# Two-layer conditional residual kernel in raw Bass: folded weights, float32r hi/lo splitting, five-engine pipeline and reused SBUF

A Trainium2 kernel in raw Bass, reviewed for correctness before it was run.

## The reference

~~~python
import numpy as np
import jax
import jax.numpy as jnp
def _softmax(x, axis=-1):
    return jax.nn.softmax(x, axis=axis)
def _gelu(x):
    return jax.nn.gelu(x, approximate=True)
def _silu(x):
    return jax.nn.silu(x)
def _sigmoid(x):
    return jax.nn.sigmoid(x)
def _layernorm(x, axis=-1, eps=1e-05):
    m = jnp.mean(x, axis=axis, keepdims=True)
    v = jnp.var(x, axis=axis, keepdims=True)
    return (x - m) / jnp.sqrt(v + eps)
def _scatter_add(tgt, idx, src, axis=0):
    return tgt.at[idx].add(src)
def _segment_sum(src, seg, n):
    return jax.ops.segment_sum(src, seg, n)
kernel_name = 'mk_cond_resid_d2_seqx_r4_c8823d'
def setup_inputs(seed: int=0):
    np.random.seed(seed)
    _w = jnp.asarray
    def _rec_inputs():
        import jax
        import jax.numpy as jnp
        _rk = jax.random.key(seed)
        x = -0.000125 + 0.9999 * jax.random.normal(jax.random.fold_in(_rk, 1), (8, 256, 1024), jnp.float32)
        _lenS = 256 - jax.random.randint(jax.random.fold_in(_rk, 7), (8,), 0, max(1, 256 // 4) + 1, jnp.int32)
        _lenS2 = 256 - jax.random.randint(jax.random.fold_in(_rk, 8), (8,), 0, max(1, 256 // 4) + 1, jnp.int32)
        condB_codebook = -0.0625 + 0.715345 * jax.random.normal(jax.random.fold_in(_rk, 11), (8,), jnp.float32)
        itok_B_0_15 = jax.random.randint(jax.random.fold_in(_rk, 12), (8,), 0, 16, jnp.int32)
        return (x, condB_codebook, itok_B_0_15)
    x, condB_codebook, itok_B_0_15 = _rec_inputs()
    def _L0_cond_setup():
        import jax, jax.numpy as jnp
        import numpy as np
        GROUP = 128
        LORA_ALPHA = 32.0
        LORA_RANK = 64
        key = jax.random.key(seed)
        k1, k2, k3, k4 = jax.random.split(key, 4)
        O, I = (1024, 1024)
        x = jax.random.normal(k1, (4, 512, I), dtype=jnp.float32)
        weight = jax.random.normal(k2, (O, I), dtype=jnp.float32) * 0.02
        wg = weight.reshape(O, I // GROUP, GROUP)
        scale_log = jnp.log(jnp.clip(jnp.max(jnp.abs(wg), axis=2, keepdims=True), 1e-05))
        codebook = jnp.array([-1.0, -0.25, 0.0, 1.0], dtype=jnp.float32)
        lora_A = jax.random.normal(k3, (LORA_RANK, I), dtype=jnp.float32) * 0.02
        lora_B = jax.random.normal(k4, (O, LORA_RANK), dtype=jnp.float32) * 0.02
        return {'x': x, 'weight': weight, 'scale_log': scale_log, 'codebook': codebook, 'lora_A': lora_A, 'lora_B': lora_B}
    _L0_cond_all = _L0_cond_setup()
    _L0_cond_in = {k: v for k, v in _L0_cond_all.items() if k in ('weight', 'scale_log', 'lora_A', 'lora_B')}
    del _L0_cond_all
    def _L1_cond_setup():
        import jax, jax.numpy as jnp
        import numpy as np
        SCALING = 16.0 / 16
        key = jax.random.key(seed)
        k1, k2, k3, k4, k5 = jax.random.split(key, 5)
        B, S, D_IN, D_OUT, R, N_ADPT = (8, 512, 1024, 1024, 16, 16)
        x = jax.random.normal(k1, (B, S, D_IN), dtype=jnp.float32)
        adapter_indices = jax.random.randint(k2, (B,), 0, N_ADPT, dtype=jnp.int32)
        W = jax.random.normal(k3, (D_IN, D_OUT), dtype=jnp.float32) * 0.02
        lora_A = jax.random.normal(k4, (N_ADPT, D_IN, R), dtype=jnp.float32) * 0.02
        lora_B = jax.random.normal(k5, (N_ADPT, R, D_OUT), dtype=jnp.float32) * 0.02
        return {'x': x, 'adapter_indices': adapter_indices, 'W': W, 'lora_A': lora_A, 'lora_B': lora_B}
    _L1_cond_all = _L1_cond_setup()
    _L1_cond_in = {k: v for k, v in _L1_cond_all.items() if k in ('W', 'lora_A', 'lora_B')}
    del _L1_cond_all
    return {'x': x, 'condB_codebook': condB_codebook, 'itok_B_0_15': itok_B_0_15, 'L0_cond_weight': _L0_cond_in['weight'], 'L0_cond_scale_log': _L0_cond_in['scale_log'], 'L0_cond_lora_A': _L0_cond_in['lora_A'], 'L0_cond_lora_B': _L0_cond_in['lora_B'], 'L1_cond_W': _L1_cond_in['W'], 'L1_cond_lora_A': _L1_cond_in['lora_A'], 'L1_cond_lora_B': _L1_cond_in['lora_B']}
def reference(x, condB_codebook, itok_B_0_15, L0_cond_weight, L0_cond_scale_log, L0_cond_lora_A, L0_cond_lora_B, L1_cond_W, L1_cond_lora_A, L1_cond_lora_B):
    import jax
    import jax.numpy as jnp
    def _L0_cond_ref(x, weight, scale_log, codebook, lora_A, lora_B):
        import jax, jax.numpy as jnp
        import numpy as np
        GROUP = 128
        LORA_ALPHA = 32.0
        LORA_RANK = 64
        O, I = weight.shape
        lora_delta = lora_B @ lora_A * (LORA_ALPHA / LORA_RANK)
        cb = codebook / jnp.clip(jnp.max(jnp.abs(codebook)), 1e-08)
        scale = jnp.exp(scale_log)
        wg = (weight + lora_delta).reshape(O, I // GROUP, GROUP)
        normalized = wg / scale
        thresholds = (cb[:-1] + cb[1:]) * 0.5
        idx = jnp.searchsorted(thresholds, normalized, side='left')
        quantized = cb[idx]
        w = jax.lax.stop_gradient(quantized - normalized) + normalized
        w_q = (w * scale).reshape(O, I)
        w_eff = w_q + lora_delta
        return x @ w_eff.T
    def _L1_cond_ref(x, adapter_indices, W, lora_A, lora_B):
        import jax, jax.numpy as jnp
        import numpy as np
        SCALING = 16.0 / 16
        base_out = jnp.einsum('bsi,io->bso', x, W)
        A = lora_A[adapter_indices]
        Bm = lora_B[adapter_indices]
        xr = jnp.einsum('bsi,bir->bsr', x, A)
        lora_out = jnp.einsum('bsr,bro->bso', xr, Bm)
        return base_out + lora_out * SCALING
    x = x + _L0_cond_ref(x, L0_cond_weight, L0_cond_scale_log, condB_codebook, L0_cond_lora_A, L0_cond_lora_B)
    x = x + _L1_cond_ref(x, itok_B_0_15, L1_cond_W, L1_cond_lora_A, L1_cond_lora_B)
    return x
_drawn_inputs = setup_inputs
def setup_inputs(seed=0):
    import zlib
    import numpy as np
    out = dict(_drawn_inputs(seed))
    spreads = {}
    factors = {}
    for name, (base, spread) in spreads.items():
        noise = np.random.default_rng([zlib.crc32(name.encode()), seed]).standard_normal(out[name].shape)
        drawn = base * np.exp(spread * noise) if base else spread * noise
        out[name] = jnp.asarray(drawn.astype(out[name].dtype))
    for name, factor in factors.items():
        out[name] = (out[name] * factor).astype(out[name].dtype)
    return out
~~~

## The kernel

A first version; none has passed the check yet.

The kernel folds both residual layers into one matrix M = (I + Weff^T)(I + W1) and a per-batch low-rank factor U = (I + Weff^T)A. Each batch then needs only x·M + (x·U)·B. The quantised Weff is built in 16 steps spread over PE, ACT, DVE and GpSimd, with searchsorted expressed as seven monotone break points, Sign masks and predicated copies. Every float32r operand except `ident_r` is split into a high and a low part to keep fp32-like accuracy. Buffers of the folding phase are closed so that the batch phase can reuse their SBUF.

~~~python
import concourse.bass as bass
from concourse import mybir
from contextlib import ExitStack
P = 128
def two_layers(nc, xT, codebook, adapter, weightT, scale_log, lora0_a, lora0_bT, w1, lora1_a, lora1_b, out):
    f32, f32r, i32, u8 = mybir.dt.float32, mybir.dt.float32r, mybir.dt.int32, mybir.dt.uint8
    ALU, ACT, AX = mybir.AluOpType, mybir.ActivationFunctionType, mybir.AxisListType
    NB = xT.shape[0]
    D = w1.shape[0]
    DT = D // P
    TOK = xT.shape[2] // DT
    TT = TOK // P
    NA, _, _, R1 = lora1_a.shape
    R0 = lora0_bT.shape[0]
    G = scale_log.shape[1] // DT
    HB = D // 2
    QI = 2
    QC = QI * P
    OP = 2
    NQ = DT // QI
    NJ = DT // OP
    STEPS = NQ * NJ
    SE = OP * QC
    NL = codebook.shape[1]
    assert 2 * R0 == P and NB * R1 == P and 8 * R1 == P and OP * QC == 512 and NL == 8 and G == DT
    ctx = ExitStack()
    def sem(name):
        return ctx.enter_context(nc.semaphore(name))
    def sb(stack, name, shape, dt):
        return stack.enter_context(nc.sbuf_tensor(name, shape, dt))
    with ctx:
        m_hi = sb(ctx, "m_hi", [P, DT, D], f32r)
        m_lo = sb(ctx, "m_lo", [P, DT, D], f32r)
        u_hi = sb(ctx, "u_hi", [P, DT, NB * R1], f32r)
        u_lo = sb(ctx, "u_lo", [P, DT, NB * R1], f32r)
        one = ExitStack()
        a0_hi = sb(one, "a0_hi", [P, D], f32r)
        a0_lo = sb(one, "a0_lo", [P, D], f32r)
        b0_hl = sb(one, "b0_hl", [P, D], f32r)
        delta = sb(one, "delta", [P, 3, SE], f32)
        wraw = sb(one, "wraw", [P, 2, OP, QC], f32)
        norm = sb(one, "norm", [P, 3, SE], f32)
        quan = sb(one, "quan", [P, 3, SE], f32)
        upper = sb(one, "upper", [P, SE], f32)
        mask = sb(one, "mask", [P, 2, NL - 1, SE], u8)
        stage = sb(one, "stage", [P, 2, D], f32)
        a1_hi = sb(one, "a1_hi", [P, DT, NB * R1], f32r)
        a1_lo = sb(one, "a1_lo", [P, DT, NB * R1], f32r)
        ident = sb(one, "ident", [P, P], f32)
        ident_r = sb(one, "ident_r", [P, P], f32r)
        cbn = sb(one, "cbn", [P, NL], f32)
        cbt = sb(one, "cbt", [P, NL], f32)
        cbmax = sb(one, "cbmax", [P, 2], f32)
        thr = sb(one, "thr", [P, NL - 1], f32)
        brk = sb(one, "brk", [P, NL - 1], f32)
        negbrk = sb(one, "negbrk", [P, NL - 1], f32)
        scale = sb(one, "scale", [P, DT * G], f32)
        rscale = sb(one, "rscale", [P, DT * G], f32)
        ex = sb(one, "ex", [P, 3, DT * G], f32)
        ki = sb(one, "ki", [P, 2, DT * G], i32)
        kb = sb(one, "kb", [P, 2, DT * G], i32)
        weff_hi = sb(one, "weff_hi", [P, 2, OP, QC], f32r)
        weff_lo = sb(one, "weff_lo", [P, 2, OP, QC], f32r)
        ut = sb(one, "ut", [P, QC], f32)
        w_hi = sb(one, "w_hi", [P, DT, D], f32r)
        w_lo = sb(one, "w_lo", [P, DT, D], f32r)
        one.close()
        x_raw = sb(ctx, "x_raw", [P, 2, DT * TOK], f32)
        b_raw = sb(ctx, "b_raw", [P, D], f32)
        x_hi = sb(ctx, "x_hi", [P, 2, DT, TOK], f32r)
        x_lo = sb(ctx, "x_lo", [P, 2, DT, TOK], f32r)
        b_hl = sb(ctx, "b_hl", [P, 2, D], f32r)
        u_st = sb(ctx, "u_st", [P, 2, DT, 4, 2, R1], f32r)
        p_hl = sb(ctx, "p_hl", [P, 2, TOK], f32r)
        y = sb(ctx, "y", [P, 2, D], f32)
        acc = [ctx.enter_context(nc.psum_tensor(f"acc{i}", [P, HB], f32)) for i in range(4)]
        ps_u = ctx.enter_context(nc.psum_tensor("ps_u", [P, HB], f32))
        ps_t = ctx.enter_context(nc.psum_tensor("ps_t", [P, HB], f32))
        ps_d = [ctx.enter_context(nc.psum_tensor(f"ps_d{i}", [P, OP, QC], f32)) for i in range(2)]
        codebook_in = sem("codebook_in")
        scale_log_in = sem("scale_log_in")
        staged_in = [sem(f"staged_in{i}") for i in range(2)]
        weight_in = [sem(f"weight_in{i}") for i in range(2)]
        x_in = [sem(f"x_in{i}") for i in range(2)]
        b_in = sem("b_in")
        y_out = [sem(f"y_out{i}") for i in range(2)]
        ident_made = sem("ident_made")
        brk_ready = sem("brk_ready")
        scale_ready = sem("scale_ready")
        diag_added = sem("diag_added")
        hi_made = sem("hi_made")
        lo_made_v = sem("lo_made_v")
        lo_made_g = sem("lo_made_g")
        vchain = sem("vchain")
        gchain = sem("gchain")
        delta_mm = sem("delta_mm")
        delta_sb = sem("delta_sb")
        wsum = sem("wsum")
        norm_ready = sem("norm_ready")
        mask_ready = sem("mask_ready")
        select_done = sem("select_done")
        weff_ready = sem("weff_ready")
        weff_hi_ready = sem("weff_hi_ready")
        weff_lo_ready = sem("weff_lo_ready")
        weff_used = sem("weff_used")
        m_acc = sem("m_acc")
        m_hi_ready = sem("m_hi_ready")
        m_lo_ready = sem("m_lo_ready")
        ut_mm = sem("ut_mm")
        ut_sb = sem("ut_sb")
        u_back = sem("u_back")
        u_hi_ready = sem("u_hi_ready")
        u_lo_ready = sem("u_lo_ready")
        x_hi_ready = sem("x_hi_ready")
        x_lo_ready = sem("x_lo_ready")
        b_hi_ready = sem("b_hi_ready")
        b_lo_ready = sem("b_lo_ready")
        u_st_ready = sem("u_st_ready")
        p_mm = sem("p_mm")
        p_hi_ready = sem("p_hi_ready")
        p_lo_ready = sem("p_lo_ready")
        y_mm = sem("y_mm")
        y_act = sem("y_act")
        y_dve = sem("y_dve")
        block = ctx.enter_context(nc.Block())
        STAGED = ["b0", "a0"] + [("w", t) for t in range(4)] + ["a1"] + [("w", t) for t in range(4, DT)]
        POOL_W = 4
        AT = {item: n for n, item in enumerate(STAGED)}
        LOADS_OF = [2, 2] + [1] * 4 + [NB] + [1] * (DT - 4)
        MASK_ORDER = [0, 4, 1, 5, 2, 6, 3]
        def by_pool(item):
            return item[0] == "w" and item[1] < POOL_W
        def stage_wait(eng, item):
            n = AT[item]
            eng.wait_ge(staged_in[n % 2], 16 * sum(LOADS_OF[n % 2:n + 1:2]))
        def low_count(item):
            same = [i for i in STAGED if by_pool(i) == by_pool(item)]
            return same.index(item) + 1
        def low_wait(eng, item):
            eng.wait_ge(lo_made_g if by_pool(item) else lo_made_v, low_count(item))
        def quarter_view(t3):
            return t3.rearrange("p (g c) -> p g c", c=P)
        @block.sync
        def _(sp):
            sp.dma_start(cbt[:], codebook).then_inc(codebook_in, 16)
            for n, item in enumerate(STAGED):
                if n >= 2:
                    sp.wait_ge(hi_made, n - 1)
                    low_wait(sp, STAGED[n - 2])
                s, done = stage[:, n % 2, :], staged_in[n % 2]
                if item == "b0":
                    sp.dma_start(s[0:R0, :], lora0_bT).then_inc(done, 16)
                    sp.dma_start(s[R0:P, :], lora0_bT).then_inc(done, 16)
                elif item == "a0":
                    sp.dma_start(s[0:R0, :], lora0_a).then_inc(done, 16)
                    sp.dma_start(s[R0:P, :], lora0_a).then_inc(done, 16)
                    sp.dma_start(ex[:, 0, :], scale_log).then_inc(scale_log_in, 16)
                elif item == "a1":
                    s4 = s.rearrange("p (t b r) -> p t b r", t=DT, b=NB)
                    for b in range(NB):
                        e = sp.value_load(adapter[0:1, b:b + 1], min_val=0, max_val=NA - 1)
                        sp.dma_start(s4[:, :, b, :], lora1_a[bass.ds(e, 1), :, :, :].rearrange(
                            "a p t r -> (a p) t r")).then_inc(done, 16)
                else:
                    t = item[1]
                    sp.dma_start(s, w1[t * P:(t + 1) * P, :]).then_inc(done, 16)
            def load_x(b, slot):
                sp.dma_start(x_raw[:, slot, :], xT[bass.ds(b, 1), :, :].rearrange(
                    "b p c -> (b p) c")).then_inc(x_in[slot], 16)
            def load_b(b):
                e = sp.value_load(adapter[0:1, bass.ds(b, 1)], min_val=0, max_val=NA - 1)
                src = lora1_b[bass.ds(e, 1), :, :].rearrange("a r n -> (a r) n")
                for g in range(P // R1):
                    sp.dma_start(b_raw[g * R1:(g + 1) * R1, :], src).then_inc(b_in, 16)
            def store(b, tt, done):
                sp.wait_ge(y_act, done)
                sp.wait_ge(y_dve, done)
                sp.dma_start(out[bass.ds(b * TT + tt, 1), :, :].rearrange("t p n -> (t p) n"),
                             y[:, tt, :]).then_inc(y_out[tt], 16)
            sp.wait_ge(delta_mm, STEPS)
            sp.wait_ge(weff_ready, STEPS)
            load_x(0, 0)
            sp.wait_ge(weff_lo_ready, STEPS)
            sp.wait_ge(weff_hi_ready, STEPS)
            load_x(1, 1)
            load_b(0)
            for b in range(NB):
                if b + 1 < NB:
                    sp.wait_ge(b_hi_ready, b + 1)
                    sp.wait_ge(b_lo_ready, b + 1)
                    load_b(b + 1)
                if b + 2 < NB:
                    sp.wait_ge(x_hi_ready, b + 1)
                    sp.wait_ge(x_lo_ready, b + 1)
                    load_x(b + 2, b % 2)
                for tt in range(TT):
                    store(b, tt, b * TT + tt + 1)
            for tt in range(TT):
                sp.wait_ge(y_out[tt], 16 * NB)
        @block.gpsimd
        def _(pool):
            g = nc.gpsimd
            chain = [0]
            def link(ins):
                chain[0] += 1
                ins.then_inc(gchain, 1)
                pool.wait_ge(gchain, chain[0])
            link(g.memset(ident[:], 0.0))
            g.affine_select(out=ident[:], in_=ident[:], compare_op=ALU.not_equal, fill=1.0, base=0,
                            pattern=[[-1, P]], channel_multiplier=1).then_inc(ident_made, 1)
            pool.wait_ge(ident_made, 1)
            def load_weight(k):
                q, j = k // NJ, k % NJ
                if k >= 2:
                    pool.wait_ge(wsum, k - 1)
                g.dma_start(wraw[:, k % 2, :, :], weightT[j, :, :, q * QC:(q + 1) * QC]
                            ).then_inc(weight_in[k % 2], 16)
            load_weight(0)
            load_weight(1)
            def diag(t):
                stage_wait(pool, ("w", t))
                d = stage[:, AT[("w", t)] % 2, t * P:(t + 1) * P]
                g.tensor_tensor(d, d, ident[:], ALU.add).then_inc(diag_added, 1)
            def low(t):
                n = AT[("w", t)]
                pool.wait_ge(diag_added, t + 1)
                pool.wait_ge(hi_made, n + 1)
                g.tensor_tensor(w_lo[:, t, :], stage[:, n % 2, :], w_hi[:, t, :].bitcast(f32),
                                ALU.subtract).then_inc(lo_made_g, 1)
            for t in range(0, POOL_W, 2):
                diag(t)
                diag(t + 1) if t == 0 else None
                low(t)
                diag(t + 1) if t else None
                low(t + 1)
            def sc(k):
                q, j = k // NJ, k % NJ
                s = scale[:].rearrange("p (t g) -> p t g", g=G)[:, j * OP:(j + 1) * OP, q * QI:(q + 1) * QI]
                return s.unsqueeze(3).broadcast_to([P, OP, QI, P])
            def dequantise(k):
                v = quan[:, k % 3, :]
                v4 = v.rearrange("p (t g c) -> p t g c", t=OP, g=QI)
                pool.wait_ge(select_done, 9 * (k + 1))
                link(g.tensor_tensor(v, v, norm[:, k % 3, :], ALU.subtract))
                link(g.tensor_tensor(v, v, norm[:, k % 3, :], ALU.add))
                link(g.tensor_tensor(v4, v4, sc(k), ALU.mult))
                pool.wait_ge(delta_sb, k + 1)
                g.tensor_tensor(v, v, delta[:, k % 3, :], ALU.add).then_inc(weff_ready, 1)
            def low_weff(k):
                pool.wait_ge(weff_hi_ready, k + 1)
                if k >= 2:
                    pool.wait_ge(weff_used, k - 1)
                g.tensor_tensor(weff_lo[:, k % 2, :, :].rearrange("p t c -> p (t c)"), quan[:, k % 3, :],
                                weff_hi[:, k % 2, :, :].rearrange("p t c -> p (t c)").bitcast(f32),
                                ALU.subtract).then_inc(weff_lo_ready, 1)
            pool.wait_ge(scale_ready, 1)
            for k in range(STEPS):
                if k:
                    low_weff(k - 1)
                if k + 2 < STEPS:
                    load_weight(k + 2)
                dequantise(k)
            low_weff(STEPS - 1)
        @block.scalar
        def _(act):
            a = nc.scalar
            def high(item, dst):
                n = AT[item]
                stage_wait(act, item)
                if item[0] == "w":
                    act.wait_ge(diag_added, item[1] + 1)
                a.activation(dst, stage[:, n % 2, :], ACT.Copy).then_inc(hi_made, 1)
            def copy_delta(k):
                act.wait_ge(delta_mm, k + 1)
                if k >= 3:
                    act.wait_ge(weff_ready, k - 2)
                a.activation(delta[:, k % 3, :], ps_d[k % 2][:].rearrange("p t c -> p (t c)"), ACT.Copy,
                             scale=0.5).then_inc(delta_sb, 1)
            def masks(k):
                act.wait_ge(norm_ready, k + 1)
                if k >= 2:
                    act.wait_ge(select_done, 9 * (k - 1))
                for i in MASK_ORDER:
                    a.activation(mask[:, k % 2, i, :], norm[:, k % 3, :], ACT.Sign,
                                 bias=negbrk[:, i:i + 1]).then_inc(mask_ready, 1)
            def high_weff(k):
                act.wait_ge(weff_ready, k + 1)
                if k >= 2:
                    act.wait_ge(weff_used, k - 1)
                    act.wait_ge(weff_lo_ready, k - 1)
                a.activation(weff_hi[:, k % 2, :, :].rearrange("p t c -> p (t c)"), quan[:, k % 3, :],
                             ACT.Copy).then_inc(weff_hi_ready, 1)
            def high_m(q):
                for i in range(QI):
                    for h in range(2):
                        act.wait_ge(m_acc, 4 * q + 2 * i + h + 1)
                        a.activation(m_hi[:, q * QI + i, h * HB:(h + 1) * HB], acc[2 * i + h][:],
                                     ACT.Copy).then_inc(m_hi_ready, 1)
            def take_ut(q):
                act.wait_ge(ut_mm, q + 1)
                if q:
                    act.wait_ge(u_back, q)
                a.activation(ut[:], ps_u[:, 0:QC], ACT.Copy).then_inc(ut_sb, 1)
            def high_u(q):
                act.wait_ge(u_back, q + 1)
                a.activation(u_hi[:, q * QI:(q + 1) * QI, :],
                             ps_t[:, 0:QC].rearrange("p (t c) -> p t c", t=QI), ACT.Copy).then_inc(u_hi_ready, 1)
            high("b0", b0_hl[:])
            high("a0", a0_hi[:])
            act.wait_ge(ident_made, 1)
            a.activation(ident_r[:], ident[:], ACT.Copy).then_inc(ident_made, 1)
            high(("w", 0), w_hi[:, 0, :])
            high(("w", 1), w_hi[:, 1, :])
            high(("w", 2), w_hi[:, 2, :])
            high(("w", 3), w_hi[:, 3, :])
            copy_delta(0)
            act.wait_ge(brk_ready, 1)
            for k in range(STEPS + 2):
                if k + 1 < STEPS:
                    copy_delta(k + 1)
                if k < STEPS:
                    masks(k)
                if k == 0:
                    high("a1", a1_hi[:].rearrange("p t c -> p (t c)"))
                    high(("w", 4), w_hi[:, 4, :])
                if k == 1:
                    high(("w", 5), w_hi[:, 5, :])
                    high(("w", 6), w_hi[:, 6, :])
                if k == 2:
                    high(("w", 7), w_hi[:, 7, :])
                if k >= 2:
                    high_weff(k - 2)
                if k >= 2 + NJ and (k - 2) % NJ == 0:
                    high_m((k - 2) // NJ - 1)
                    take_ut((k - 2) // NJ - 1)
                if k >= 3 + NJ and (k - 3) % NJ == 0:
                    high_u((k - 3) // NJ - 1)
            def high_x(b):
                act.wait_ge(x_in[b % 2], 16 * (b // 2 + 1))
                if b >= 2:
                    act.wait_ge(y_mm, 2 * TT * (b - 1))
                a.activation(x_hi[:, b % 2, :, :].rearrange("p t c -> p (t c)"), x_raw[:, b % 2, :],
                             ACT.Copy).then_inc(x_hi_ready, 1)
            def high_b(b):
                act.wait_ge(b_in, 16 * (P // R1) * (b + 1))
                if b >= 2:
                    act.wait_ge(y_mm, 2 * TT * (b - 1))
                a.activation(b_hl[:, b % 2, :], b_raw[:], ACT.Copy).then_inc(b_hi_ready, 1)
            def stack_u(b):
                if b >= 2:
                    act.wait_ge(p_mm, b - 1)
                for c, u in enumerate((u_hi, u_lo)):
                    src = u[:, :, b * R1:(b + 1) * R1].bitcast(f32).unsqueeze(2).broadcast_to([P, DT, 4, R1])
                    a.activation(u_st[:, b % 2, :, :, c, :], src, ACT.Copy).then_inc(u_st_ready, 1)
            act.wait_ge(weff_lo_ready, STEPS)
            high_x(0)
            high_m(NQ - 1)
            take_ut(NQ - 1)
            high_u(NQ - 1)
            act.wait_ge(u_hi_ready, NQ)
            act.wait_ge(u_lo_ready, NQ)
            stack_u(0)
            high_b(0)
            for b in range(NB):
                if b + 1 < NB:
                    high_x(b + 1)
                    stack_u(b + 1)
                act.wait_ge(p_mm, b + 1)
                if b >= 2:
                    act.wait_ge(y_mm, 2 * TT * (b - 1))
                a.activation(p_hl[:, b % 2, :], ps_u[:, 0:TOK], ACT.Copy).then_inc(p_hi_ready, 1)
                if b + 1 < NB:
                    high_b(b + 1)
                for tt in range(TT):
                    act.wait_ge(y_mm, 2 * (b * TT + tt) + 1)
                    if b:
                        act.wait_ge(y_out[tt], 16 * b)
                    a.activation(y[:, tt, 0:HB], acc[2 * tt][:], ACT.Copy).then_inc(y_act, 1)
        @block.vector
        def _(dve):
            v = nc.vector
            chain = [0]
            def link(ins):
                chain[0] += 1
                ins.then_inc(vchain, 1)
                dve.wait_ge(vchain, chain[0])
            def low(item, dst, rows=slice(0, P), hi=None):
                n = AT[item]
                dve.wait_ge(hi_made, n + 1)
                v.tensor_tensor(dst, stage[rows, n % 2, :], hi, ALU.subtract).then_inc(lo_made_v, 1)
            dve.wait_ge(codebook_in, 16)
            link(v.tensor_scalar(cbn[:], cbt[:], -1.0, None, ALU.mult))
            link(v.tensor_tensor(cbn[:], cbn[:], cbt[:], ALU.max))
            link(v.reduce_max(cbmax[:, 0:1], cbn[:], AX.X))
            link(v.tensor_scalar(cbmax[:, 0:1], cbmax[:, 0:1], 1e-8, None, ALU.max))
            link(v.reciprocal(cbmax[:, 1:2], cbmax[:, 0:1]))
            link(v.tensor_scalar(cbn[:], cbt[:], cbmax[:, 1:2], None, ALU.mult))
            link(v.tensor_tensor(thr[:], cbn[:, 0:NL - 1], cbn[:, 1:NL], ALU.add))
            link(v.tensor_scalar(thr[:], thr[:], 0.5, None, ALU.mult))
            link(v.tensor_copy(brk[:, 3:4], thr[:, 3:4]))
            link(v.tensor_tensor(brk[:, 1:2], thr[:, 1:2], brk[:, 3:4], ALU.min))
            link(v.tensor_tensor(brk[:, 5:6], thr[:, 5:6], brk[:, 3:4], ALU.max))
            link(v.tensor_tensor(brk[:, 2:5:2], thr[:, 2:5:2], brk[:, 1:4:2], ALU.max))
            link(v.tensor_tensor(brk[:, 2:5:2], brk[:, 2:5:2], brk[:, 3:6:2], ALU.min))
            link(v.tensor_tensor(brk[:, 0:1], thr[:, 0:1], brk[:, 1:2], ALU.min))
            link(v.tensor_tensor(brk[:, 6:7], thr[:, 6:7], brk[:, 5:6], ALU.max))
            v.tensor_scalar(negbrk[:], brk[:], -1.0, None, ALU.mult).then_inc(brk_ready, 1)
            low("b0", b0_hl[R0:P, :], slice(R0, P), b0_hl[R0:P, :].bitcast(f32))
            low("a0", a0_lo[:], hi=a0_hi[:].bitcast(f32))
            x_, r_, p_ = ex[:, 0, :], ex[:, 1, :], ex[:, 2, :]
            dve.wait_ge(scale_log_in, 16)
            link(v.tensor_scalar(x_, x_, -104.0, 89.5, ALU.max, ALU.min))
            link(v.tensor_scalar(ki[:, 1, :], x_, 1.4426950408889634, None, ALU.mult))
            link(v.tensor_copy(p_, ki[:, 1, :]))
            link(v.scalar_tensor_tensor(out=r_, in0=p_, scalar=-0.693359375, in1=x_, op0=ALU.mult, op1=ALU.add))
            link(v.scalar_tensor_tensor(out=r_, in0=p_, scalar=2.12194440e-4, in1=r_, op0=ALU.mult, op1=ALU.add))
            link(v.tensor_scalar(p_, r_, 1.0 / 5040, None, ALU.mult))
            for c in (1.0 / 720, 1.0 / 120, 1.0 / 24, 1.0 / 6, 0.5, 1.0):
                link(v.scalar_tensor_tensor(out=p_, in0=p_, scalar=c, in1=r_, op0=ALU.add, op1=ALU.mult))
            link(v.tensor_scalar(p_, p_, 1.0, None, ALU.add))
            link(v.tensor_scalar(ki[:, 0, :], ki[:, 1, :], 1, None, ALU.arith_shift_right))
            link(v.tensor_tensor(ki[:, 1, :], ki[:, 1, :], ki[:, 0, :], ALU.subtract))
            link(v.tensor_scalar(kb[:], ki[:], 127.0, None, ALU.add))
            link(v.tensor_scalar(kb[:], kb[:], 23, None, ALU.logical_shift_left))
            link(v.tensor_tensor(p_, p_, kb[:, 0, :].bitcast(f32), ALU.mult))
            link(v.tensor_tensor(scale[:], p_, kb[:, 1, :].bitcast(f32), ALU.mult))
            v.reciprocal(rscale[:], scale[:]).then_inc(scale_ready, 1)
            dve.wait_ge(scale_ready, 1)
            def normalise(k):
                q, j = k // NJ, k % NJ
                dve.wait_ge(delta_sb, k + 1)
                dve.wait_ge(weight_in[k % 2], 16 * (k // 2 + 1))
                if k >= 3:
                    dve.wait_ge(weff_ready, k - 2)
                n = norm[:, k % 3, :]
                v.tensor_tensor(n, delta[:, k % 3, :], wraw[:, k % 2, :, :].rearrange("p t c -> p (t c)"),
                                ALU.add).then_inc(wsum, 1)
                dve.wait_ge(wsum, k + 1)
                n4 = n.rearrange("p (t g c) -> p t g c", t=OP, g=QI)
                r = rscale[:].rearrange("p (t g) -> p t g", g=G)[:, j * OP:(j + 1) * OP, q * QI:(q + 1) * QI]
                v.tensor_tensor(n4, n4, r.unsqueeze(3).broadcast_to([P, OP, QI, P]),
                                ALU.mult).then_inc(norm_ready, 1)
            def select(k):
                lower = quan[:, k % 3, :]
                if k >= 3:
                    dve.wait_ge(weff_lo_ready, k - 2)
                    dve.wait_ge(weff_hi_ready, k - 2)
                done = 9 * k
                if k:
                    dve.wait_ge(select_done, done)
                v.tensor_copy(lower, cbn[:, 0:1].broadcast_to([P, SE])).then_inc(select_done, 1)
                v.tensor_copy(upper[:], cbn[:, 4:5].broadcast_to([P, SE])).then_inc(select_done, 1)
                done += 2
                for n, i in enumerate(MASK_ORDER):
                    dve.wait_ge(mask_ready, 7 * k + n + 1)
                    dve.wait_ge(select_done, done + n - 1 + (i == 3))
                    dst = upper[:] if i > 3 else lower
                    data = upper[:] if i == 3 else cbn[:, i + 1:i + 2].broadcast_to([P, SE])
                    v.copy_predicated(dst, mask[:, k % 2, i, :], data).then_inc(select_done, 1)
            def low_m(q):
                for i in range(QI):
                    for h in range(2):
                        n = 4 * q + 2 * i + h + 1
                        dve.wait_ge(m_hi_ready, n)
                        s = slice(h * HB, (h + 1) * HB)
                        v.tensor_tensor(m_lo[:, q * QI + i, s], acc[2 * i + h][:],
                                        m_hi[:, q * QI + i, s].bitcast(f32), ALU.subtract).then_inc(m_lo_ready, 1)
            def low_u(q):
                dve.wait_ge(u_hi_ready, q + 1)
                v.tensor_tensor(u_lo[:, q * QI:(q + 1) * QI, :],
                                ps_t[:, 0:QC].rearrange("p (t c) -> p t c", t=QI),
                                u_hi[:, q * QI:(q + 1) * QI, :].bitcast(f32), ALU.subtract).then_inc(u_lo_ready, 1)
            def diag(t):
                stage_wait(dve, ("w", t))
                dve.wait_ge(diag_added, t)
                d = stage[:, AT[("w", t)] % 2, t * P:(t + 1) * P]
                v.tensor_tensor(d, d, ident[:], ALU.add).then_inc(diag_added, 1)
            def low_w(t):
                dve.wait_ge(diag_added, t + 1)
                low(("w", t), w_lo[:, t, :], hi=w_hi[:, t, :].bitcast(f32))
            normalise(0)
            for k in range(STEPS + 1):
                if k + 1 < STEPS:
                    normalise(k + 1)
                if k == 0:
                    diag(4)
                if k < STEPS:
                    select(k)
                if k == 0:
                    low("a1", a1_lo[:].rearrange("p t c -> p (t c)"),
                        hi=a1_hi[:].rearrange("p t c -> p (t c)").bitcast(f32))
                    low_w(4)
                    diag(5)
                if k == 1:
                    low_w(5)
                    diag(6)
                    low_w(6)
                    diag(7)
                if k == 2:
                    low_w(7)
                if k >= 1 + NJ and (k - 1) % NJ == 0 and k < STEPS:
                    low_m((k - 1) // NJ - 1)
                if k >= 2 + NJ and (k - 2) % NJ == 0:
                    low_u((k - 2) // NJ - 1)
            def low_x(b):
                dve.wait_ge(x_hi_ready, b + 1)
                v.tensor_tensor(x_lo[:, b % 2, :, :].rearrange("p t c -> p (t c)"), x_raw[:, b % 2, :],
                                x_hi[:, b % 2, :, :].rearrange("p t c -> p (t c)").bitcast(f32),
                                ALU.subtract).then_inc(x_lo_ready, 1)
            def low_b(b):
                dve.wait_ge(b_hi_ready, b + 1)
                v.tensor_tensor(b_hl[P // 2:P, b % 2, :], b_raw[P // 2:P, :],
                                b_hl[P // 2:P, b % 2, :].bitcast(f32), ALU.subtract).then_inc(b_lo_ready, 1)
            low_x(0)
            low_m(NQ - 1)
            low_u(NQ - 1)
            low_b(0)
            for b in range(NB):
                if b + 1 < NB:
                    low_x(b + 1)
                dve.wait_ge(p_hi_ready, b + 1)
                for g in (1, 3):
                    s = slice(32 * g, 32 * g + 32)
                    v.tensor_tensor(p_hl[s, b % 2, :], ps_u[s, 0:TOK], p_hl[s, b % 2, :].bitcast(f32),
                                    ALU.subtract).then_inc(p_lo_ready, 1)
                if b + 1 < NB:
                    low_b(b + 1)
                for tt in range(TT):
                    dve.wait_ge(y_mm, 2 * (b * TT + tt) + 2)
                    if b:
                        dve.wait_ge(y_out[tt], 16 * b)
                    v.tensor_copy(y[:, tt, HB:D], acc[2 * tt + 1][:]).then_inc(y_dve, 1)
        @block.tensor
        def _(pe):
            t_ = nc.tensor
            def delta_product(k):
                q, j = k // NJ, k % NJ
                if k >= 2:
                    pe.wait_ge(delta_sb, k - 1)
                for t in range(OP):
                    rows = b0_hl[:, (j * OP + t) * P:(j * OP + t + 1) * P]
                    for n, a0 in enumerate((a0_hi, a0_lo)):
                        last = t_.matmul(ps_d[k % 2][:, t, :], rows, a0[:, q * QC:(q + 1) * QC],
                                         start=(n == 0), stop=(n == 1))
                last.then_inc(delta_mm, 1)
            def w_ready(t):
                if t >= 0:
                    pe.wait_ge(hi_made, AT[("w", t)] + 1)
                    low_wait(pe, ("w", t))
            def accumulate(k):
                q, j = k // NJ, k % NJ
                first, last_step = j == 0, j == NJ - 1
                pe.wait_ge(weff_hi_ready, k + 1)
                pe.wait_ge(weff_lo_ready, k + 1)
                if q == 0:
                    for t in range(OP):
                        w_ready(j * OP + t)
                for i in range(QI):
                    for h in range(2):
                        if first and q:
                            pe.wait_ge(m_hi_ready, 4 * (q - 1) + 2 * i + h + 1)
                            pe.wait_ge(m_lo_ready, 4 * (q - 1) + 2 * i + h + 1)
                        bank, cols = acc[2 * i + h][:], slice(h * HB, (h + 1) * HB)
                        for t in range(OP):
                            o = j * OP + t
                            hi = weff_hi[:, k % 2, t, i * P:(i + 1) * P]
                            lo = weff_lo[:, k % 2, t, i * P:(i + 1) * P]
                            t_.matmul(bank, hi, w_hi[:, o, cols], start=first and t == 0, stop=False)
                            t_.matmul(bank, hi, w_lo[:, o, cols], start=False, stop=False)
                            t_.matmul(bank, lo, w_hi[:, o, cols], start=False, stop=False)
                        if last_step:
                            t_.matmul(bank, ident_r[:], w_hi[:, q * QI + i, cols], start=False, stop=False)
                            t_.matmul(bank, ident_r[:], w_lo[:, q * QI + i, cols], start=False,
                                      stop=True).then_inc(m_acc, 1)
                if k == 0:
                    pe.wait_ge(lo_made_v, low_count("a1"))
                if first and q:
                    pe.wait_ge(ut_sb, q)
                for t in range(OP):
                    o = j * OP + t
                    hi, lo = weff_hi[:, k % 2, t, :], weff_lo[:, k % 2, t, :]
                    t_.matmul(ps_u[:, 0:QC], a1_hi[:, o, :], hi, start=first and t == 0, stop=False)
                    t_.matmul(ps_u[:, 0:QC], a1_lo[:, o, :], hi, start=False, stop=False)
                    last = t_.matmul(ps_u[:, 0:QC], a1_hi[:, o, :], lo, start=False, stop=False)
                last.then_inc(weff_used, 1)
                if last_step:
                    for i in range(QI):
                        for n, a1 in enumerate((a1_hi, a1_lo)):
                            last = t_.matmul(ps_u[:, i * P:(i + 1) * P], a1[:, q * QI + i, :], ident_r[:],
                                             start=False, stop=(i == QI - 1 and n == 1))
                    last.then_inc(ut_mm, 1)
            def turn_u(q):
                pe.wait_ge(ut_sb, q + 1)
                if q:
                    pe.wait_ge(u_lo_ready, q)
                for i in range(QI):
                    last = t_.transpose(ps_t[:, i * P:(i + 1) * P], ut[:, i * P:(i + 1) * P], ident[:])
                last.then_inc(u_back, 1)
            pe.wait_ge(hi_made, AT["a0"] + 1)
            pe.wait_ge(lo_made_v, low_count("a0"))
            delta_product(0)
            delta_product(1)
            delta_product(2)
            pe.wait_ge(ident_made, 2)
            for k in range(STEPS):
                if k + 3 < STEPS:
                    delta_product(k + 3)
                accumulate(k)
                if k >= NJ and k % NJ == 0:
                    turn_u(k // NJ - 1)
            turn_u(NQ - 1)
            for b in range(NB):
                s = b % 2
                pe.wait_ge(x_hi_ready, b + 1)
                pe.wait_ge(x_lo_ready, b + 1)
                pe.wait_ge(u_st_ready, 2 * (b + 1))
                if b:
                    pe.wait_ge(p_lo_ready, 2 * b)
                    pe.wait_ge(p_hi_ready, b)
                for i in range(DT):
                    ust = u_st[:, s, i, :, :, :].rearrange("p a c r -> p (a c r)")
                    for n, xx in enumerate((x_hi, x_lo)):
                        last = t_.matmul(ps_u[:, 0:TOK], ust, xx[:, s, i, :], start=(i == 0 and n == 0),
                                         stop=(i == DT - 1 and n == 1))
                last.then_inc(p_mm, 1)
                for tt in range(TT):
                    tok = slice(tt * P, (tt + 1) * P)
                    for h in range(2):
                        bank, cols = acc[2 * tt + h][:], slice(h * HB, (h + 1) * HB)
                        if b:
                            pe.wait_ge(y_dve if h else y_act, TT * (b - 1) + tt + 1)
                        else:
                            pe.wait_ge(m_hi_ready, 4 * NQ)
                            pe.wait_ge(m_lo_ready, 4 * NQ)
                        for i in range(DT):
                            t_.matmul(bank, x_hi[:, s, i, tok], m_hi[:, i, cols], start=(i == 0), stop=False)
                            t_.matmul(bank, x_hi[:, s, i, tok], m_lo[:, i, cols], start=False, stop=False)
                            t_.matmul(bank, x_lo[:, s, i, tok], m_hi[:, i, cols], start=False, stop=False)
                        pe.wait_ge(p_lo_ready, 2 * (b + 1))
                        pe.wait_ge(b_lo_ready, b + 1)
                        t_.matmul(bank, p_hl[:, s, tok], b_hl[:, s, cols], start=False,
                                  stop=True).then_inc(y_mm, 1)
def kernel(x, condB_codebook, itok_B_0_15, L0_cond_weight, L0_cond_scale_log, L0_cond_lora_A,
           L0_cond_lora_B, L1_cond_W, L1_cond_lora_A, L1_cond_lora_B):
    import numpy as np
    import concourse.bacc as bacc
    from concourse import mybir
    from concourse.bass_utils import run_bass_kernel_spmd
    B, S, D = x.shape
    T = D // P
    NA, _, R = L1_cond_lora_A.shape
    laid = {
        "xT": np.asarray(x).reshape(B, S, T, P).transpose(0, 3, 2, 1).reshape(B, P, T * S),
        "codebook": np.tile(np.asarray(condB_codebook)[None, :], (P, 1)),
        "adapter": np.asarray(itok_B_0_15).reshape(1, B),
        "weight": np.asarray(L0_cond_weight).reshape(T // 2, 2, P, D).transpose(0, 2, 1, 3),
        "scale_log": np.asarray(L0_cond_scale_log).reshape(T, P, -1).transpose(1, 0, 2).reshape(P, -1),
        "lora0_a": np.asarray(L0_cond_lora_A),
        "lora0_bT": np.asarray(L0_cond_lora_B).T,
        "w1": np.asarray(L1_cond_W),
        "lora1_a": np.asarray(L1_cond_lora_A).reshape(NA, T, P, R).transpose(0, 2, 1, 3),
        "lora1_b": np.asarray(L1_cond_lora_B),
    }
    nc = bacc.Bacc("TRN2", target_bir_lowering=False, num_devices=1)
    arrays, args = {}, []
    for name, a in laid.items():
        a = np.ascontiguousarray(a)
        arrays[name] = a
        args.append(nc.dram_tensor(name, a.shape, mybir.dt.from_np(a.dtype), kind="ExternalInput").ap())
    args.append(nc.dram_tensor("y_out", (B * S // P, P, D), mybir.dt.float32, kind="ExternalOutput").ap())
    two_layers(nc, *args)
    r = run_bass_kernel_spmd(nc, [arrays], core_ids=[0])
    return r.results[0]["y_out"].reshape(B, S, D)
~~~

## The check

The check is the build for the chip, then a run in the instruction-level simulator with its race detector on. The run must end, and the outputs must be finite and agree with the reference within bounds. The ways it can end:

A. it passes
B. a data race: two accesses to the same memory (SBUF, PSUM or DRAM) that nothing orders, a PSUM bank conflict among them
C. a semaphore race: a wait that different increments can meet, or an increment or clear that is not ordered with a wait and can change what the wait sees
D. deadlock or hang: instructions wait on each other for ever, whether the build finds the cycle, the simulator stops, or the run times out
E. NaN or inf turns up in an output or on the way
F. wrong values: finite, but they differ from the reference by more than the check allows
G. a read of memory that was never written or still holds another tile's data, or an access out of bounds
H. the build refuses the kernel: no space, an operand or instruction that the hardware rules do not allow, or a check of the builder such as low-precision accumulation
I. the chip stops the program with an error

## The review, before the run

**SBUF space.** The lasting tensors take 73,728 B per partition and the `one` stack about 138,690 B, so about 212,416 B in all. The Trainium skill's SBUF page leaves about 208 KiB (212,992 B) after the DMA scratch. It fits with under 600 B to spare, so coarse padding or builder constants could break it. PSUM is 4 `acc` + `ps_u` + `ps_t` + 2 `ps_d` = 8 banks, exactly full.

**Memory reused after `one.close()`** (offsets from the end of `u_lo`):
- `x_raw` slot 0 covers `a0_hi` and `a0_lo`. SP waits `delta_mm >= STEPS`, after PE's last read.
- `x_raw` slot 1 and `b_raw` cover `b0_hl`, `delta` and `wraw` slot 0. Their last readers precede `weff_ready`, `weff_hi_ready` and `weff_lo_ready` at 16.
- `x_hi` covers `wraw` slot 1, `norm`, `quan` and `upper`. ACT first runs `act.wait_ge(weff_lo_ready, STEPS)`.
- `x_lo` slot 0 covers `mask` and 1 KiB of `stage`, both consumed before `x_hi_ready`. Slot 1 reaches into `a1_hi`, but `low_x(1)` follows `low_u(NQ - 1)`, which follows PE's final `u_back`.
- `b_hl`, `u_st` and `p_hl` cover `a1`, `ident`, the scale tables and `weff`. ACT writes them only after `u_back` 4.
- `y` covers `ut` and `w_hi[0..1]`, and is written only after `y_mm`.

**Step pipeline.**
- `quan`, `norm` and `delta` have three slots, guarded by `k - 2` counts. `mask`, `wraw` and `weff` have two, guarded by `select_done`, `wsum` and `weff_used`.
- Each `select` makes 9 increments. The wait `done + n - 1 + (i == 3)` gives 9k+1, 9k+2, … 9k+6 and finally 9k+8, so each predicated copy sees its predecessor on the same destination. The `i == 3` copy sees all earlier ones.
- `low_m(0)` at DVE trip 5 needs ACT trip 6. That trip needs `normalise(6)`, already issued, and `dp(7)`, which PE issues before `accumulate(4)`. No cycle.
- `copy_delta(8)` needs PE trip 5, hence `accumulate(4)` and `turn_u(0)`. Both depend only on ACT trip 6, DVE trip 5 and pool step 5. The same holds shifted by 4 for each q.

**Staging.** `LOADS_OF` gives slot 0 the sum 2+1+1+8 = 12 loads by `a1`, so the wait is for 192. `diag_added` has two writers, but DVE waits for `t` before adding, so no wait is ambiguous.

**Batch loop.** There are four `y_mm` increments per batch. Reuse of `x_hi`, `b_hl` and `p_hl` waits for the batch two back, and `u_st` waits on `p_mm`. `y_out[tt] >= 16 * b` protects `y`. Each `acc` bank waits for its own evacuator. ACT and DVE reads of `ps_u` and `ps_t` are serialised by `p_hi_ready` and `u_hi_ready`.

**PSUM groups.** `ps_d` and `ps_t` run closed groups one after another. `ps_u` starts over 256 columns and ends with four 128-column identity products; only the last carries `stop`. The skill's PSUM page says `last_mm` has no effect on hardware, but a strict group checker might object.

**Algebra and layout.** The clamped `brk` reproduces the 3-1/5-0/2/4/6 search tree even for an unsorted codebook. Strict Sign matches `side='left'`. The row stacking in `b0_hl`, `u_st`, `p_hl` and `b_hl` sums to the full hi/lo product. Scale groups and the chunk order of M agree with the host layouts.

**Numerics.** Multiplying by `rscale` instead of dividing can flip only a handful of quantiser choices. The hand-written exp relies on conversion to i32 rounding to nearest.

**Least trusted place.** ACT writes `ACT.Sign` into a `u8` mask. The value -1 must saturate to 0. If it wrapped to 255, every predicate with x below the break would fire and the output would be wrong. No line of code protects this; it rests on saturating conversion. Smaller doubts are GpSimd writing float32r outputs and `value_load` reading DRAM directly.

Chances: A 62%, B 6%, C 2%, D 3%, E 1%, F 11%, G 2%, H 11%, I 2%.

Forecast: A.

## The result

The version passed the check.

## Why

The check passed, so no race, stall, refusal or value error was found. No earlier try or ablation is shown. The slips below are worked from the code and were not run.

**PE's lead on the delta products.** In code order, ACT trip k runs `copy_delta(k + 1)`, later `high_weff(k - 2)`. PE runs `delta_product(k + 3)` and then `accumulate(k)`. `delta_product(k + 1)` is therefore issued in PE trip k-2, ahead of `accumulate(k - 2)`.

With a lead of two, `delta_product(3)` would stand behind `accumulate(0)`. ACT trip 2 would wait in `copy_delta(3)`. PE would wait in `accumulate(0)` for `weff_hi_ready` 1, which `high_weff(0)` makes later in that ACT trip. That is a deadlock.

A tight case is DVE trip 5. `low_m(0)` waits for `high_m(0)` in ACT trip 6, behind `copy_delta(7)` and `masks(6)`. `delta_product(7)` precedes `accumulate(4)`, and `normalise(6)` opens DVE trip 5, so both are met.

**The predicated copies.** `dve.wait_ge(select_done, done + n - 1 + (i == 3))` asks for 9k+1 to 9k+6, then 9k+8. The last copy reads `upper`, whose last writer makes the increment to 9k+8. Without `(i == 3)` it would wait for 9k+7, and that write and read would be unordered. The Trainium skill's VectorE page says program order on the engine does not make such a read safe.

**Memory used again after `one.close()`.** The load of batch 1 lands on `b0_hl` and on `delta` slots 0 and 1. `sp.wait_ge(weff_ready, STEPS)` orders it after GpSimd's last read of `delta`. With `delta_mm` alone, the DMA could overwrite `delta` while GpSimd was still adding it.

`x_lo` slot 1 and `b_hl` reach into `a1_hi` and `a1_lo`. Their writers follow the fourth `u_back`, which PE issues after its last product with `a1`.

**Slots in the batch loop.** `act.wait_ge(y_mm, 2 * TT * (b - 1))` is 4 at b = 2, exactly batch 0's four increments. With `b - 2` it would be 0, and `x_hi` slot 0 could be overwritten while PE read it.

**PSUM.** The eight banks are all used, but never by two open accumulation groups in one bank. Each `acc` bank has one evacuator at a time: `low_m` waits for `m_hi_ready`, and in the batch loop ACT and DVE take different banks. The second `start` in a `ps_d` bank comes only after the first group has ended.

**Values.** The break points are clamped as a tree with root 3, children 1 and 5, and leaves 0, 2, 4 and 6. They are therefore in ascending order even for an unsorted codebook, which the chained predicated copies need. The stacked rows in `b0_hl`, `u_st`, `p_hl` and `b_hl` give every high and low cross product once.

**Masks.** If the -1 from `ACT.Sign` in the `u8` mask counted as true, nearly every element would take the last code. Such a gross error should not agree with the reference, so the pass indicates that -1 does not select.

**Space.** The plain sizes add to 73,728 + 138,652 = 212,380 B per partition, against about 212,992. The build accepted it.

**Not settled.** The output error, the bounds of the check and the number of quantiser choices flipped by `rscale` are not shown. Nor is the byte that -1 becomes.

## On a chip

The simulator pass leaves open how the chip's ScalarE converts the -1 of `ACT.Sign` to `u8`, and how closely its float32r products follow the simulated ones. The code depends on both, and nothing shown gives either on a chip. No chip run is shown.

## The review in hindsight

The forecast was right. Two steps decided it. One was the walk through DVE trip 5 and ACT trip 6, with `delta_product(7)` found ahead of `accumulate(4)`. The other was the byte map of what each batch buffer covers after `one.close()`, with a wait named for each overlap it listed. By plain sizes `y` also covers the last 412 B of `weff_lo`, which the map leaves out; the same `y_mm` wait guards it.

The least trusted place was well chosen. No line protects the `u8` mask, and apart from the run nothing shown bears on that doubt for the simulator.

One numerical claim was too strong: "The hand-written exp relies on conversion to i32 rounding to nearest." The code copies the integer back with `link(v.tensor_copy(p_, ki[:, 1, :]))` and forms `r_` from that copy. Truncation would therefore only widen |r| to about 0.693. The first term dropped from the series, r^8/40320, is then about 1.3e-6. The result would be slightly less exact, but the reduction holds in either rounding mode.

## What to carry to other kernels

When several engines run a software pipeline, write down for each trip which product is issued ahead of which wait; a lead one step shorter can close a cycle. When closed buffers are reused, map the new buffers byte by byte onto the old ones and name the last access, read or write, to each overlap. In a chain of predicated copies, count increments up to the last writer of each operand, and keep a semaphore wait even between dependent instructions of one VectorE queue.
